# A change to a kernel

A Trainium2 kernel in raw Bass for eight cores. Each change is traced through the code before it is run; then its result is given, and at the end why.

## The inputs

From the reference program:

~~~python
kernel_name = 'mk_conv_seq_d1_conv_nchw512_6cd7ee'
_drawn_inputs = setup_inputs
def setup_inputs(seed: int = 0):
    np.random.seed(seed)
    _w = jnp.asarray
    def _rec_inputs():
        import jax
        import jax.numpy as jnp
        _gk = jax.random.key(seed)
        x = -9.26e-05 + 0.9999 * jax.random.normal(jax.random.fold_in(_gk, 1), (8, 512, 96, 96), jnp.float32)
        return x
    x = _rec_inputs()
    def _L0_conv_setup():
        import jax, jax.numpy as jnp
        import numpy as np
        C = 512
        CQK = C // 8
        key = jax.random.key(seed)
        ks = jax.random.split(key, 8)
        x = jax.random.normal(ks[0], (8, C, 96, 96), dtype=jnp.float32)
        wq = jax.random.normal(ks[1], (CQK, C), dtype=jnp.float32) * 0.02
        bq = jnp.zeros((CQK,), dtype=jnp.float32)
        wk = jax.random.normal(ks[2], (CQK, C), dtype=jnp.float32) * 0.02
        bk = jnp.zeros((CQK,), dtype=jnp.float32)
        wv = jax.random.normal(ks[3], (C, C), dtype=jnp.float32) * 0.02
        bv = jnp.zeros((C,), dtype=jnp.float32)
        gamma = jnp.ones((1,), dtype=jnp.float32) * 0.5
        return {'x': x, 'wq': wq, 'bq': bq, 'wk': wk, 'bk': bk, 'wv': wv, 'bv': bv, 'gamma': gamma}
    _L0_conv_all = _L0_conv_setup()
    _L0_conv_in = {k: v for k, v in _L0_conv_all.items() if k in ('wq', 'bq', 'wk', 'bk', 'wv', 'bv', 'gamma', )}
    del _L0_conv_all
    return {
        "x": x,
        "L0_conv_wq": _L0_conv_in["wq"],
        "L0_conv_bq": _L0_conv_in["bq"],
        "L0_conv_wk": _L0_conv_in["wk"],
        "L0_conv_bk": _L0_conv_in["bk"],
        "L0_conv_wv": _L0_conv_in["wv"],
        "L0_conv_bv": _L0_conv_in["bv"],
        "L0_conv_gamma": _L0_conv_in["gamma"],
    }
def setup_inputs(seed=0):
    import zlib
    import numpy as np
    out = dict(_drawn_inputs(seed))
    spreads = {'L0_conv_bq': (0.0, 0.299), 'L0_conv_bk': (0.0, 0.8), 'L0_conv_bv': (0.0, 0.1)}
    factors = {}
    for name, (base, spread) in spreads.items():
        noise = np.random.default_rng([zlib.crc32(name.encode()), seed]).standard_normal(out[name].shape)
        drawn = base * np.exp(spread * noise) if base else spread * noise
        out[name] = jnp.asarray(drawn.astype(out[name].dtype))
    for name, factor in factors.items():
        out[name] = (out[name] * factor).astype(out[name].dtype)
    return out
~~~

## The kernel

This version passes the check below.

~~~python
from contextlib import ExitStack
import concourse.bass as bass
from concourse import mybir
ALU = mybir.AluOpType
ACT = mybir.ActivationFunctionType
AX_X = mybir.AxisListType.X
F32 = mybir.dt.float32
F32R = mybir.dt.float32r
P = 128
def build(nc, x, x_cols, x_pix, wqk_t, bqk, wv_t, bv, gamma, out):
    C, H, W = x.shape
    CQK = wqk_t.shape[1] // 2
    KT = C // P
    L = H
    PIX = H * W
    LINES = 4
    UP = LINES * L
    COLS = W // LINES
    ROWS = H // LINES
    UNITS = COLS + ROWS
    TURNED = 5
    AHEAD = 5
    EARLY = 3
    FIRST = 2
    BLOCK = 32
    TERMS = 3
    assert H == W and 2 * CQK == P and C % P == 0 and W % LINES == 0 and UP <= 512 and LINES == KT == 4
    x_blocks = x.rearrange("(k p) h w -> p k (h w)", p=P)
    x_col_blocks = x_cols.rearrange("(k p) w h -> p k (w h)", p=P)
    out_blocks = out.rearrange("(k p) h w -> p k (h w)", p=P)
    wv_tiles = wv_t.rearrange("(k p) c -> p k c", p=P)
    with ExitStack() as ctx:
        def sb(name, shape, dt=F32, stack=ctx):
            return stack.enter_context(nc.sbuf_tensor(name, shape, dt))
        def ps(name):
            return ctx.enter_context(nc.psum_tensor(name, [P, 512], F32))
        def sem(name):
            return ctx.enter_context(nc.semaphore(name))
        with ExitStack() as columns_only:
            wqk_hi = sb("wqk_hi", [P, KT, P], F32R, columns_only)
            wqk_lo = sb("wqk_lo", [P, KT, P], F32R, columns_only)
            x_hi = sb("x_hi", [P, KT, UP], F32R, columns_only)
            x_lo = sb("x_lo", [P, KT, UP], F32R, columns_only)
            arrivals = sb("arrivals", [P, KT * C], F32, columns_only)
            q_line = sb("q_line", [CQK, UP], F32, columns_only)
            probs_turned_odd = sb("probs_turned_odd", [L, LINES, L], F32, columns_only)
            probs_odd = sb("probs_odd", [L, LINES, L], F32, columns_only)
        wv_hi = sb("wv_hi", [P, KT, C], F32R)
        wv_lo = sb("wv_lo", [P, KT, C], F32R)
        y_hi = sb("y_hi", [P, KT, UP], F32R)
        y_lo = sb("y_lo", [P, KT, UP], F32R)
        sb("beyond_columns", [P, KT * C + 3 * UP - 2 * KT * UP])
        x_in = arrivals[:, 0:KT * UP].rearrange("p (k n) -> p k n", k=KT)
        wqk_raw = arrivals[:, KT * UP:KT * (UP + P)].rearrange("p (k c) -> p k c", k=KT)
        wv_raw = arrivals[:, :].rearrange("p (k c) -> p k c", k=KT)
        y = sb("y", [P, KT, PIX])
        qk = sb("qk", [P, PIX])
        x_early = [None] + [y[:, :, t * UP:(t + 1) * UP] for t in range(1, EARLY + 1)]
        k_line = sb("k_line", [CQK, UP])
        x_turned = sb("x_turned", [L, TURNED, C])
        probs_even = sb("probs_even", [L, LINES, L])
        probs_turned_even = sb("probs_turned_even", [L, LINES, L])
        small = sb("small", [P, 2 + 2 * KT + 3 * LINES])
        bqk_col = small[:, 0:1]
        gamma_col = small[:, 1:2]
        bv_col = small[:, 2:2 + KT]
        bias_col = small[:, 2 + KT:2 + 2 * KT]
        neg_max, row_sum, row_inv = [
            small[0:L, 2 + 2 * KT + LINES * n:2 + 2 * KT + LINES * (n + 1)] for n in range(3)]
        v_ps = [ps("v_ps%d" % m) for m in range(KT)]
        y_ps = [ps("y_ps0"), ps("y_ps1"), ps("y_ps2")]
        score_banks = [ps("score_bank"), v_ps[1]]
        qk_ps = [bank[:, 0:UP] for bank in (v_ps[0], y_ps[2])]
        score_ps = [bank[0:L, 0:UP].rearrange("h (j g) -> h j g", j=LINES) for bank in score_banks]
        place = [u % 2 if u <= COLS + 1 else 0 for u in range(UNITS)]
        scores_of = [score_ps[n] for n in place]
        probs_of = [[probs_even, probs_odd][n] for n in place]
        turned_of = [[probs_turned_even, probs_turned_odd][n] for n in place]
        def unit_before(u):
            return next((n for n in range(u - 1, -1, -1) if place[n] == place[u]), None)
        y_bank = [[y_ps[0], y_ps[1], v_ps[2], v_ps[3]][line % 4] if line < W else y_ps[line % 3]
                  for line in range(W + H)]
        def line_before(line):
            return next((n for n in range(line - 1, -1, -1) if y_bank[n] is y_bank[line]), None)
        def y_tile(line):
            return y_bank[line][:, 0:KT * L].rearrange("p (k g) -> p k g", k=KT)
        wqk_in, small_in = sem("wqk_in"), sem("small_in")
        wv_in = [sem("wv_in%d" % k) for k in range(KT)]
        x_arrived = [sem("x_arrived%d" % k) for k in range(KT)]
        x_early_in = [None] + [[sem("x_early_in%d_%d" % (t, k)) for k in range(KT)] for t in range(1, EARLY + 1)]
        turned_in = [sem("turned_in%d" % n) for n in range(TURNED)]
        rest_in = [sem("rest_in0"), sem("rest_in1")]
        out_stored = sem("out_stored")
        proj_done, scores_done, mix_done = sem("proj_done"), sem("scores_done"), sem("mix_done")
        y_used, v_done = sem("y_used"), sem("v_done")
        wv_hi_done = sem("wv_hi_done")
        x_hi_done, qk_out, exp_done, row_staged, y_hi_done = (
            sem("x_hi_done"), sem("qk_out"), sem("exp_done"), sem("row_staged"), sem("y_hi_done"))
        wqk_hi_done, wqk_lo_done = sem("wqk_hi_done"), sem("wqk_lo_done")
        first_x_lo_done, bias_done = sem("first_x_lo_done"), sem("bias_done")
        max_done, inv_done, probs_done, turn_done = (
            sem("max_done"), sem("inv_done"), sem("probs_done"), sem("turn_done"))
        column_staged, out_done = sem("column_staged"), sem("out_done")
        odd_y_out, y_out = sem("odd_y_out"), sem("y_out")
        def y_taken(line):
            if line < W:
                return (odd_y_out if line % 2 else y_out), line // 2 + 1
            return y_out, W // 2 + line - W + 1
        wv_scaled, wv_lo_done = sem("wv_scaled"), sem("wv_lo_done")
        x_lo_done, y_lo_done = sem("x_lo_done"), sem("y_lo_done")
        def x_split(t, k):
            if t < FIRST:
                return first_x_lo_done, t * KT + k + 1
            return x_lo_done, (t - FIRST) * KT + k + 1
        def x_of(t):
            return x_early[t] if 1 <= t <= EARLY else x_in
        def row_pixels(row, n):
            return slice(row * W, (row + n) * W)
        def group(g):
            return row_pixels(g * LINES, LINES)
        def y_column(line):
            return y[:, :, :].rearrange("p k (h w) -> p k h w", w=W)[:, :, :, line]
        def by_columns(t, unit):
            return t.rearrange("p (h w) -> p w h", w=W)[:, unit * LINES:(unit + 1) * LINES, :]
        block = ctx.enter_context(nc.Block())
        @block.sync
        def _(sp):
            def load_x(t, k):
                if t >= 1:
                    before = t - 1 if t > EARLY + 1 else 0
                    sp.wait_ge(*x_split(before, k))
                sp.dma_start(x_in[:, k, :], x_col_blocks[:, k, t * UP:(t + 1) * UP]).then_inc(x_arrived[k], 16)
            def load_early_x(t, k):
                sp.dma_start(x_early[t][:, k, :], x_col_blocks[:, k, t * UP:(t + 1) * UP])\
                  .then_inc(x_early_in[t][k], 16)
            def load_turned(line):
                if line >= TURNED:
                    sp.wait_ge(mix_done, line - TURNED + 1)
                pixels = x_pix[:, line, :] if line < W else x_pix[line - W, :, :]
                sp.dma_start(x_turned[:, line % TURNED, :], pixels).then_inc(turned_in[line % TURNED], 16)
            def load_wv(k):
                sp.wait_ge(*x_split(COLS - 1, KT - 1))
                sp.dma_start(wv_raw[:, k, :], wv_tiles[:, k, :]).then_inc(wv_in[k], 16)
            def load_rest(g):
                sp.wait_ge(y_lo_done, (g + 1) * KT)
                sp.dma_start(y[:, :, group(g)], x_blocks[:, :, group(g)]).then_inc(rest_in[g % 2], 16)
            sp.dma_start(wqk_raw, wqk_t.rearrange("(k p) c -> p k c", p=P)).then_inc(wqk_in, 16)
            for k in range(KT):
                load_x(0, k)
            for k in range(KT - 1):
                load_early_x(1, k)
            sp.dma_start(bqk_col, bqk).then_inc(small_in, 16)
            sp.dma_start(bv_col, bv).then_inc(small_in, 16)
            sp.dma_start(gamma_col, gamma.to_broadcast([P, 1])).then_inc(small_in, 16)
            load_early_x(1, KT - 1)
            for k in range(KT):
                load_early_x(2, k)
            for n in range(LINES):
                load_early_x(3, n)
                load_turned(n)
            load_turned(LINES)
            for k in range(KT):
                load_x(EARLY + 1, k)
            for t in range(COLS):
                for j in range(LINES):
                    load_turned(t * LINES + j + TURNED)
                    if t == 0 and j == LINES - 1:
                        for k in range(KT):
                            load_x(AHEAD, k)
                    elif 1 <= t < COLS - AHEAD:
                        load_x(t + AHEAD, j)
                    if t + AHEAD == COLS + 1:
                        load_wv(j)
            for g in range(-2, ROWS):
                for j in range(LINES):
                    if g >= 0 and j == LINES - 1:
                        for m in range(KT):
                            if m % 2 == 1 or g == ROWS - 1:
                                ms = slice(m, m + 1) if g == ROWS - 1 else slice(m - 1, m + 1)
                                sp.wait_ge(out_done, g * KT + m + 1)
                                sp.dma_start(out_blocks[:, ms, group(g)],
                                             y[:, ms, group(g)]).then_inc(out_stored, 16)
                    line = (COLS + g + 2) * LINES + j + TURNED
                    if line < UNITS * LINES:
                        load_turned(line)
                    if g == 0 and j == 0:
                        load_rest(0)
                if 0 <= g < ROWS - 1:
                    load_rest(g + 1)
            sp.wait_ge(out_stored, 16 * (2 * (ROWS - 1) + KT))
        @block.tensor
        def _(pe):
            def project(t, ks=range(KT)):
                for k in ks:
                    if t >= 2 and k == 0:
                        pe.wait_ge(qk_out, t - 1)
                    for n, (w, xs) in enumerate([(wqk_hi, x_hi), (wqk_lo, x_hi), (wqk_hi, x_lo)]):
                        if t == 0 and k == 0 and n < TERMS - 1:
                            pe.wait_ge([wqk_hi_done, wqk_lo_done][n], 1)
                        if n == 0:
                            pe.wait_ge(x_hi_done, t * KT + k + 1)
                        if n == TERMS - 1:
                            pe.wait_ge(*x_split(t, k))
                        mm = pe.matmul(qk_ps[t % 2], w[:, k, :], xs[:, k, :], start=(k == 0 and n == 0),
                                       stop=(k == KT - 1 and n == TERMS - 1))
                    mm.then_inc(proj_done, 1)
            def scores(u):
                if unit_before(u) is not None:
                    pe.wait_ge(exp_done, unit_before(u) + 1)
                if u < COLS:
                    pe.wait_ge(column_staged, u + 1)
                else:
                    pe.wait_ge(row_staged, u - COLS + 1)
                for j in range(LINES):
                    line = slice(j * L, (j + 1) * L)
                    q = q_line[:, line] if u < COLS else qk[0:CQK, row_pixels((u - COLS) * LINES + j, 1)]
                    mm = pe.matmul(scores_of[u][:, j, :], q, k_line[:, line], start=True, stop=True)
                mm.then_inc(scores_done, 1)
            def mix(u, j):
                line = u * LINES + j
                if j == 0:
                    pe.wait_ge(turn_done, u + 1)
                pe.wait_ge(turned_in[line % TURNED], (line // TURNED + 1) * 16)
                if line_before(line) is not None:
                    pe.wait_ge(*y_taken(line_before(line)))
                for k in range(KT):
                    mm = pe.matmul(y_tile(line)[:, k, :], x_turned[:, line % TURNED, k * P:(k + 1) * P],
                                   turned_of[u][:, j, :], start=True, stop=True)
                mm.then_inc(mix_done, 1)
            def values(g, k, m):
                if g == 0 and k == 0 and m == 0:
                    pe.wait_ge(wv_hi_done, KT)
                    pe.wait_ge(wv_lo_done, KT)
                if k == 0 and g >= 1:
                    pe.wait_ge(out_done, (g - 1) * KT + m + 1)
                for n, (w, ys) in enumerate([(wv_hi, y_hi), (wv_lo, y_hi), (wv_hi, y_lo)]):
                    if m == 0 and n == 0:
                        pe.wait_ge(y_hi_done, g * KT + k + 1)
                    if m == 0 and n == TERMS - 1:
                        pe.wait_ge(y_lo_done, g * KT + k + 1)
                    mm = pe.matmul(v_ps[m][:, 0:UP], w[:, k, m * P:(m + 1) * P], ys[:, k, :],
                                   start=(k == 0 and n == 0), stop=(k == KT - 1 and n == TERMS - 1))
                if k == KT - 1:
                    mm.then_inc(v_done, 1)
                elif m == KT - 1:
                    mm.then_inc(y_used, 1)
            project(0)
            project(1, range(0, 2))
            scores(0)
            project(1, range(2, KT))
            project(2)
            for j in range(LINES):
                mix(0, j)
                if j == 0:
                    scores(1)
                else:
                    project(3, [j - 1])
            scores(2)
            project(3, [KT - 1])
            mix(1, 0)
            project(4, [0])
            mix(1, 1)
            project(4, range(1, KT))
            scores(3)
            mix(1, 2)
            mix(1, 3)
            for t in range(2, COLS):
                scores(t + 2)
                if t + 3 < COLS:
                    project(t + 3)
                for j in range(LINES):
                    mix(t, j)
            scores(COLS + 2)
            for u in range(COLS, COLS + 2):
                for j in range(LINES):
                    mix(u, j)
            for g in range(ROWS - 1):
                u = COLS + g + 2
                for k in range(KT):
                    for m in range(KT):
                        values(g, k, m)
                    if k == 0 and u + 1 < UNITS:
                        scores(u + 1)
                    if k >= 1 and u < UNITS:
                        mix(u, k - 1)
                if u < UNITS:
                    mix(u, LINES - 1)
            for m in range(KT):
                for k in range(KT):
                    values(ROWS - 1, k, m)
        @block.scalar
        def _(act):
            def split_x(t, k):
                if 1 <= t <= EARLY:
                    act.wait_ge(x_early_in[t][k], 16)
                else:
                    act.wait_ge(x_arrived[k], (t - EARLY + 1) * 16 if t > EARLY else 16)
                if t >= 1:
                    act.wait_ge(proj_done, (t - 1) * KT + k + 1)
                act.copy(x_hi[:, k, :], x_of(t)[:, k, :]).then_inc(x_hi_done, 1)
            def take_qk(t):
                act.wait_ge(proj_done, (t + 1) * KT)
                act.activation(by_columns(qk[:, :], t), qk_ps[t % 2].rearrange("p (w h) -> p w h", h=H), ACT.Identity,
                               bias=bqk_col).then_inc(qk_out, 1)
            def take_column(line):
                act.wait_ge(mix_done, line + 1)
                if line == 1:
                    act.wait_ge(*x_split(EARLY, KT - 1))
                act.copy(y_column(line), y_tile(line)).then_inc(odd_y_out, 1)
            def split_wv(k):
                act.wait_ge(wv_scaled, k + 1)
                act.wait_ge(proj_done, COLS * KT)
                act.copy(wv_hi[:, k, :], wv_raw[:, k, :]).then_inc(wv_hi_done, 1)
            def stage_row(g):
                act.wait_ge(scores_done, COLS + g)
                act.copy(k_line[:, :], qk[CQK:P, group(g)]).then_inc(row_staged, 1)
            def exps(u):
                act.wait_ge(max_done, u + 1)
                if unit_before(u) is not None:
                    act.wait_ge(turn_done, unit_before(u) + 1)
                for j in range(LINES):
                    e = act.activation(probs_of[u][:, j, :], scores_of[u][:, j, :], ACT.Exp, bias=neg_max[:, j:j + 1],
                                       accum_out=row_sum[:, j:j + 1])
                e.then_inc(exp_done, 1)
                if COLS - 1 <= u < UNITS - 1:
                    stage_row(u + 1 - COLS)
            def split_y(g, k):
                act.wait_ge(*y_taken(W + (g + 1) * LINES - 1))
                if g >= 1 and k < KT - 1:
                    act.wait_ge(y_used, (g - 1) * (KT - 1) + k + 1)
                elif g >= 1:
                    act.wait_ge(v_done, g * KT)
                act.copy(y_hi[:, k, :], y[:, k, group(g)]).then_inc(y_hi_done, 1)
            for t in range(4):
                for k in range(KT):
                    if t == 1 and k == KT - 1:
                        act.wait_ge(small_in, 16 * 3)
                        take_qk(0)
                    split_x(t, k)
                    if t == 2 and k == 1:
                        exps(0)
                if t == 2:
                    take_qk(1)
                if t == 3:
                    take_qk(2)
                    exps(1)
            for t in range(COLS):
                if t >= 1:
                    take_column(t * LINES - 1)
                for k in range(KT):
                    if t + 4 < COLS:
                        split_x(t + 4, k)
                    if t == 0 and k == 1:
                        take_column(1)
                if t + 3 < COLS:
                    take_qk(t + 3)
                exps(t + 2)
                if t >= 1:
                    take_column(t * LINES + 1)
                if t >= COLS - 3:
                    split_wv(t - (COLS - 3))
            take_column(W - 1)
            exps(COLS + 2)
            split_wv(KT - 1)
            act.wait_ge(wv_lo_done, KT)
            for k in range(KT):
                split_y(0, k)
            for g in range(ROWS):
                u = COLS + g + 2
                for k in range(KT):
                    if g + 1 < ROWS:
                        split_y(g + 1, k)
                    if k == 0 and u + 1 < UNITS:
                        exps(u + 1)
        @block.vector
        def _(dve):
            def split_x(t, k):
                dve.wait_ge(x_hi_done, t * KT + k + 1)
                dve.tensor_tensor(x_lo[:, k, :], x_of(t)[:, k, :], x_hi[:, k, :].bitcast(F32), ALU.subtract)\
                    .then_inc(first_x_lo_done, 1)
            def stage_column(t):
                dve.wait_ge(qk_out, t + 1)
                if t >= 1:
                    dve.wait_ge(scores_done, t)
                dve.tensor_copy(q_line[:, :].rearrange("p (w h) -> p w h", h=H), by_columns(qk[0:CQK, :], t))
                dve.tensor_copy(k_line[:, :].rearrange("p (w h) -> p w h", h=H), by_columns(qk[CQK:P, :], t))\
                   .then_inc(column_staged, 1)
            def row_max(u):
                dve.wait_ge(scores_done, u + 1)
                dve.tensor_reduce(neg_max, scores_of[u], AX_X, ALU.max, negate=True).then_inc(max_done, 1)
            def divide(u):
                dve.wait_ge(exp_done, u + 1)
                dve.reciprocal(row_inv, row_sum).then_inc(inv_done, 1)
                dve.wait_ge(inv_done, u + 1)
                dve.tensor_tensor(probs_of[u][:, :, :], probs_of[u][:, :, :],
                                  row_inv.rearrange("h (j o) -> h j o", o=1).to_broadcast([L, LINES, L]),
                                  ALU.mult).then_inc(probs_done, 1)
            def turn(u):
                if unit_before(u) is not None:
                    dve.wait_ge(mix_done, (unit_before(u) + 1) * LINES)
                dve.wait_ge(probs_done, u + 1)
                for a in range(0, L, BLOCK):
                    for b in range(0, L, BLOCK):
                        d = dve.transpose(turned_of[u][b:b + BLOCK, :, a:a + BLOCK],
                                          probs_of[u][a:a + BLOCK, :, b:b + BLOCK])
                d.then_inc(turn_done, 1)
            def take_column(line):
                dve.wait_ge(mix_done, line + 1)
                if line == 0:
                    dve.wait_ge(*x_split(EARLY, KT - 1))
                dve.tensor_copy(y_column(line), y_tile(line)).then_inc(y_out, 1)
            def add_row(line):
                if line == W:
                    dve.wait_ge(*y_taken(W - 2))
                    dve.wait_ge(*y_taken(W - 1))
                dve.wait_ge(mix_done, line + 1)
                row = y[:, :, row_pixels(line - W, 1)]
                dve.tensor_tensor(row, y_tile(line), row, ALU.add).then_inc(y_out, 1)
            def take_output(g, m):
                if m == 0:
                    dve.wait_ge(rest_in[g % 2], (g // 2 + 1) * 16)
                dve.wait_ge(v_done, g * KT + m + 1)
                rest = y[:, m, group(g)]
                dve.scalar_tensor_tensor(out=rest, in0=v_ps[m][:, 0:UP], scalar=bias_col[:, m:m + 1], in1=rest,
                                         op0=ALU.add, op1=ALU.add).then_inc(out_done, 1)
            dve.wait_ge(wqk_in, 16)
            dve.tensor_copy(wqk_hi[:, :, :], wqk_raw).then_inc(wqk_hi_done, 1)
            dve.wait_ge(wqk_hi_done, 1)
            dve.tensor_tensor(wqk_lo[:, :, :], wqk_raw, wqk_hi[:, :, :].bitcast(F32), ALU.subtract)\
                .then_inc(wqk_lo_done, 1)
            for t in range(FIRST):
                for k in range(KT):
                    if t == 1 and k == KT - 1:
                        stage_column(0)
                    split_x(t, k)
            row_max(0)
            dve.wait_ge(small_in, 16 * 3)
            dve.tensor_scalar(bias_col, bv_col, gamma_col, 2.0, ALU.mult, ALU.mult).then_inc(bias_done, 1)
            divide(0)
            turn(0)
            stage_column(1)
            row_max(1)
            stage_column(2)
            divide(1)
            for t in range(COLS):
                if t >= 2:
                    take_column(t * LINES - 2)
                    row_max(t + 2)
                turn(t + 1)
                if t == 0:
                    take_column(0)
                if t < 2:
                    row_max(t + 2)
                if t < COLS - 3:
                    stage_column(t + 3)
                take_column(t * LINES if t >= 1 else 2)
                divide(t + 2)
            take_column(W - 2)
            row_max(COLS + 2)
            turn(COLS + 1)
            for j in range(LINES):
                if j == 2:
                    divide(COLS + 2)
                add_row(W + j)
            for j in range(LINES):
                if j == 1:
                    turn(COLS + 2)
                add_row(W + LINES + j)
            dve.wait_ge(bias_done, 1)
            for g in range(ROWS):
                u = COLS + g + 2
                if u + 1 < UNITS:
                    row_max(u + 1)
                    divide(u + 1)
                if u < UNITS:
                    add_row(u * LINES)
                    add_row(u * LINES + 1)
                for m in range(KT):
                    take_output(g, m)
                if u < UNITS:
                    add_row(u * LINES + 2)
                    add_row(u * LINES + 3)
                if u + 1 < UNITS:
                    turn(u + 1)
        @block.gpsimd
        def _(pool):
            def split_x(t, k):
                pool.wait_ge(x_hi_done, t * KT + k + 1)
                pool.tensor_tensor(x_lo[:, k, :], x_of(t)[:, k, :], x_hi[:, k, :].bitcast(F32), ALU.subtract)\
                    .then_inc(x_lo_done, 1)
            def split_y(g, k):
                pool.wait_ge(y_hi_done, g * KT + k + 1)
                if g == 0 and k == 2:
                    pool.wait_ge(mix_done, (COLS + 2) * LINES)
                pool.tensor_tensor(y_lo[:, k, :], y[:, k, group(g)], y_hi[:, k, :].bitcast(F32), ALU.subtract)\
                    .then_inc(y_lo_done, 1)
            for t in range(FIRST, COLS):
                for k in range(KT):
                    split_x(t, k)
            pool.wait_ge(small_in, 16 * 3)
            for k in range(KT):
                pool.wait_ge(wv_in[k], 16)
                pool.tensor_scalar(wv_raw[:, k, :], wv_raw[:, k, :], gamma_col, None, ALU.mult).then_inc(wv_scaled, 1)
            for k in range(KT):
                pool.wait_ge(wv_hi_done, k + 1)
                pool.tensor_tensor(wv_lo[:, k, :], wv_raw[:, k, :], wv_hi[:, k, :].bitcast(F32), ALU.subtract)\
                    .then_inc(wv_lo_done, 1)
            for g in range(ROWS):
                for k in range(KT):
                    split_y(g, k)
def kernel(x, L0_conv_wq, L0_conv_bq, L0_conv_wk, L0_conv_bk, L0_conv_wv, L0_conv_bv, L0_conv_gamma):
    import numpy as np
    import concourse.bacc as bacc
    from concourse.bass_utils import run_bass_kernel_spmd
    x = np.ascontiguousarray(x)
    cores, C = x.shape[0], x.shape[1]
    images = [{"x": x[b],
               "x_cols": np.ascontiguousarray(x[b].transpose(0, 2, 1)),
               "x_pix": np.ascontiguousarray(x[b].transpose(1, 2, 0))} for b in range(cores)]
    shared = {
        "wqk_t": np.ascontiguousarray(np.concatenate([L0_conv_wq, L0_conv_wk]).T),
        "bqk": np.concatenate([L0_conv_bq, L0_conv_bk]).reshape(P, 1),
        "wv_t": np.ascontiguousarray(np.asarray(L0_conv_wv).T),
        "bv": np.ascontiguousarray(np.asarray(L0_conv_bv).reshape(C // P, P).T),
        "gamma": np.asarray(L0_conv_gamma).reshape(1, 1),
    }
    nc = bacc.Bacc("TRN2", target_bir_lowering=False, num_devices=cores, dynamic_dma_scratch_size=64)
    args = [nc.dram_tensor(n, a.shape, mybir.dt.from_np(a.dtype), kind="ExternalInput").ap()
            for n, a in {**images[0], **shared}.items()]
    out = nc.dram_tensor("out", x.shape[1:], F32, kind="ExternalOutput").ap()
    build(nc, *args, out)
    r = run_bass_kernel_spmd(nc, [{**image, **shared} for image in images], core_ids=list(range(cores)))
    return np.stack([r.results[b]["out"] for b in range(cores)])
~~~

## The check

Each version is built for the chip and then run in the instruction-level simulator with its race detector on. The run must end, and the outputs must be finite and agree with the reference within bounds. A version can fail by a data race, a semaphore race, a deadlock, NaN or inf, wrong values, a read of memory that it has not written, or a refusal by the build. The simulator fills memory that was never written with NaN and refuses most reads of bytes that still belong to an earlier tile.

## Change 1, to the kernel above

~~~diff
--- before.py
+++ after.py
@@ -42,7 +42,7 @@
             x_hi = sb("x_hi", [P, KT, UP], F32R, columns_only)
             x_lo = sb("x_lo", [P, KT, UP], F32R, columns_only)
             arrivals = sb("arrivals", [P, KT * C], F32, columns_only)
-            q_line = sb("q_line", [CQK, UP], F32, columns_only)
+            qk_line = sb("qk_line", [P, UP], F32, columns_only)
             probs_turned_odd = sb("probs_turned_odd", [L, LINES, L], F32, columns_only)
             probs_odd = sb("probs_odd", [L, LINES, L], F32, columns_only)
         wv_hi = sb("wv_hi", [P, KT, C], F32R)
@@ -56,7 +56,7 @@
         y = sb("y", [P, KT, PIX])
         qk = sb("qk", [P, PIX])
         x_early = [None] + [y[:, :, t * UP:(t + 1) * UP] for t in range(1, EARLY + 1)]
-        k_line = sb("k_line", [CQK, UP])
+        k_line = sb("k_line", [P, UP])
         x_turned = sb("x_turned", [L, TURNED, C])
         probs_even = sb("probs_even", [L, LINES, L])
         probs_turned_even = sb("probs_turned_even", [L, LINES, L])
@@ -98,6 +98,7 @@
             sem("x_hi_done"), sem("qk_out"), sem("exp_done"), sem("row_staged"), sem("y_hi_done"))
         wqk_hi_done, wqk_lo_done = sem("wqk_hi_done"), sem("wqk_lo_done")
         first_x_lo_done, bias_done = sem("first_x_lo_done"), sem("bias_done")
+        pad_zeroed = sem("pad_zeroed")
         max_done, inv_done, probs_done, turn_done = (
             sem("max_done"), sem("inv_done"), sem("probs_done"), sem("turn_done"))
         column_staged, out_done = sem("column_staged"), sem("out_done")
@@ -205,6 +206,8 @@
                                        stop=(k == KT - 1 and n == TERMS - 1))
                     mm.then_inc(proj_done, 1)
             def scores(u):
+                if u == 0:
+                    pe.wait_ge(pad_zeroed, 1)
                 if unit_before(u) is not None:
                     pe.wait_ge(exp_done, unit_before(u) + 1)
                 if u < COLS:
@@ -213,8 +216,8 @@
                     pe.wait_ge(row_staged, u - COLS + 1)
                 for j in range(LINES):
                     line = slice(j * L, (j + 1) * L)
-                    q = q_line[:, line] if u < COLS else qk[0:CQK, row_pixels((u - COLS) * LINES + j, 1)]
-                    mm = pe.matmul(scores_of[u][:, j, :], q, k_line[:, line], start=True, stop=True)
+                    q_over_k = qk_line[:, line] if u < COLS else qk[:, row_pixels((u - COLS) * LINES + j, 1)]
+                    mm = pe.matmul(scores_of[u][:, j, :], q_over_k, k_line[:, line], start=True, stop=True)
                 mm.then_inc(scores_done, 1)
             def mix(u, j):
                 line = u * LINES + j
@@ -313,7 +316,7 @@
                 act.copy(wv_hi[:, k, :], wv_raw[:, k, :]).then_inc(wv_hi_done, 1)
             def stage_row(g):
                 act.wait_ge(scores_done, COLS + g)
-                act.copy(k_line[:, :], qk[CQK:P, group(g)]).then_inc(row_staged, 1)
+                act.copy(k_line[0:CQK, :], qk[CQK:P, group(g)]).then_inc(row_staged, 1)
             def exps(u):
                 act.wait_ge(max_done, u + 1)
                 if unit_before(u) is not None:
@@ -382,8 +385,8 @@
                 dve.wait_ge(qk_out, t + 1)
                 if t >= 1:
                     dve.wait_ge(scores_done, t)
-                dve.tensor_copy(q_line[:, :].rearrange("p (w h) -> p w h", h=H), by_columns(qk[0:CQK, :], t))
-                dve.tensor_copy(k_line[:, :].rearrange("p (w h) -> p w h", h=H), by_columns(qk[CQK:P, :], t))\
+                dve.tensor_copy(qk_line[:, :].rearrange("p (w h) -> p w h", h=H), by_columns(qk[:, :], t))
+                dve.tensor_copy(k_line[0:CQK, :].rearrange("p (w h) -> p w h", h=H), by_columns(qk[CQK:P, :], t))\
                    .then_inc(column_staged, 1)
             def row_max(u):
                 dve.wait_ge(scores_done, u + 1)
@@ -494,6 +497,8 @@
                     pool.wait_ge(mix_done, (COLS + 2) * LINES)
                 pool.tensor_tensor(y_lo[:, k, :], y[:, k, group(g)], y_hi[:, k, :].bitcast(F32), ALU.subtract)\
                     .then_inc(y_lo_done, 1)
+            pool.memset(k_line[CQK:P, :], 0.0).then_inc(pad_zeroed, 1)
+            pool.wait_ge(pad_zeroed, 1)
             for t in range(FIRST, COLS):
                 for k in range(KT):
                     split_x(t, k)
~~~

### Trace

1. Hunks in order.
- `q_line` [CQK, UP] becomes `qk_line` [P, UP] in `columns_only`, 64 to 128 partitions.
- `k_line` goes from [CQK, UP] to [P, UP].
- New semaphore `pad_zeroed`.
- `scores(0)` gains `pe.wait_ge(pad_zeroed, 1)`.
- `scores` takes a 128-partition stationary operand, `qk_line[:, line]` or `qk[:, row]`, against a 128-partition `k_line[:, line]`.
- `stage_row` writes `k_line[0:CQK, :]`.
- `stage_column` copies all 128 partitions of `qk` to `qk_line`, and writes `k_line[0:CQK, :]`.
- Pool starts with a memset of `k_line[CQK:P, :]` and a wait on it.

2. Sizes. UP = 4*96 = 384, so each line buffer has 1536 bytes per partition before and after; only the partition count changes, and free bytes per partition do not. The columns-only sum in fp32 words stays 512+512+1536+1536+2048+384+384+384 = 7296. The later set is 2048+2048+1536+1536 = 7168, and `beyond_columns` is 2048+1152-3072 = 128, giving 7296 again. `y` therefore starts where it did.

3. Names. Does any use of `q_line` survive? Its uses were the allocation, the `q = ...` line in `scores` and the first copy in `stage_column`; all three are rewritten. `qk_line` is used in exactly those places. `pad_zeroed` is created among the other semaphores, before the engine blocks. The semaphore count stays below the 256 on the core, of which some are reserved.

4. Arithmetic of the new product. Stationary [128, 96]: rows 0-63 are q, rows 64-127 are k. Moving [128, 96]: rows 0-63 are k, rows 64-127 should be zero. The matmul contracts over partitions (`lhsT.T @ rhs`), so the result is q·k plus k·0. The additional terms are exact zeros provided the upper k values are finite and the pad is really zero. The output remains [96, 96] at `scores_of[u][:, j, :]`, within one bank (4*96 = 384 fp32). Each j is a single `start=True, stop=True` matmul, so clearing the bank's written bits cannot spoil an open sum. Both operands are fp32, start at partition 0 and have 128 partitions.

5. Who writes the pad? `pool.memset(k_line[CQK:P, :], 0.0).then_inc(pad_zeroed, 1)` is the first Pool instruction and waits on nothing. It covers partitions 64-127 and all 384 columns. The destination is SBUF, which GpSimd may write. Later writers of `k_line` are `stage_column` and `stage_row`, both now restricted to `0:CQK`. Had `stage_row` kept `k_line[:, :]`, its shape would disagree with the 64-partition source; `k_line[0:CQK, :]` matches `qk[CQK:P, group(g)]` at [64, 384]. `k_line` is allocated on the persistent stack, so no columns-only tensor or later tensor shares its bytes. The zeros live through unit 47.

6. Is the first read of the pad ordered? PE executes `scores(0)` first of all the units, and it opens with `pe.wait_ge(pad_zeroed, 1)`. The increment is attached to the memset itself; the Trainium skill's GPSIMD page says write completion means the data has landed in SBUF and covers all eight cores. One increment and two waits, both for 1, with no clear: no different increment can meet either wait. PE's later units come after that wait. Pool's own `wait_ge(pad_zeroed, 1)` follows its memset and is met by it, so neither wait can close a cycle.

7. `qk` upper rows in `stage_column(t)`. `take_qk(t)` writes `by_columns(qk[:, :], t)` for all 128 partitions with bias, then increments `qk_out`. `dve.wait_ge(qk_out, t + 1)` precedes the enlarged copy. For t = 0 it needs 1, for t = 12 it needs 13, for t = 23 it needs 24. Source and destination patterns are both [128, 4, 96] after the rearrange, so the copy covers all of `qk_line`. Partitions 64-127 are thus written before any PE read.

8. `column_staged` is incremented by the second copy only. Could PE read `qk_line` before the first copy lands? The two copies are consecutive on VectorE; the skill describes that queue as strict FIFO and the pipeline as emptying before the next op starts. The caveat there concerns a following op reading fresh data on the same engine; the second copy reads `qk` and writes `k_line`, not `qk_line`. Both copies remain in program order with their destinations disjoint, and the second still moves 64 partitions. The larger first copy has no more elements per partition than before, so this closes.

9. Reuse of the lines. `stage_column(t)` waits `scores_done >= t` for t ≥ 1, hence scores(t-1) has finished reading all 128 rows of both buffers. The increment sits on the last of four matmuls, and matmuls complete in program order by the skill's TensorE page. For t = 23 the wait is 23, meaning units 0 to 22 are done. That covers the newly read upper rows too.

10. Row units. `scores(24)` reads `qk[:, row_pixels(0, 1)]`, which crosses all 24 column groups. Is every upper-row pixel written? PE has waited `column_staged >= 24` for scores(23); DVE raised that after `qk_out >= 24`. All 9216 pixels on all partitions are therefore present. `stage_row(0)` waits `scores_done >= 24` before overwriting `k_line[0:64]`, and PE waits `row_staged >= 1`. For u = 47, g = 23: `scores_done >= 47`, `row_staged >= 24`. `stage_row` and PE now both read `qk[64:128]`, but two reads do not conflict, and nothing writes `qk` after `take_qk(23)`.

11. Overlay on the wider `qk_line`. In words it lies at 6144-6528. `y_lo` spans 5632-7168, so `y_lo[:, 1, :]` (6016-6400) and `y_lo[:, 2, :]` (6400-6784) cover it, now on partitions 64-127 as well. Can Pool write there while scores(23) reads? `split_y(0, 1)` waits `y_hi_done >= 2`; ACT raises that after `y_taken(W + 3)`, which DVE reaches after `mix_done >= 100`. PE issues line 99 after scores(23), so both its reads and the staging writes precede the overlay. No row unit touches `qk_line`.

12. PSUM and row tiles. Scores previously used 64 contraction rows, now 128. The output banks, `exp_done` waits and `scores_done` increments are the same, so no new bank meeting arises. fp32 contents in the pad stay 0.0; k values are ordinary projections plus a bias, so no 0·inf appears.

13. Weighing. No fault emerged: no space growth, no unwritten rows, no new cycle. The riskiest new access is PE's read of `k_line[64:128]` in the first unit, closed by `pe.wait_ge(pad_zeroed, 1)`; next is the row read of `qk[64:128]`, closed by the `column_staged` chain. The forecast is that the version passes.

Verdict before the run: it passes the check (chance of passing: 95 in 100).

### Result

The version passed the check. It also gave the right result on a Trainium2 chip.

## Why change 1 passed

A near version failed with a data race:

~~~text
RaceCondition: Serialization hazard (Pool instruction with Q7 core 0 writing SBUF partitions 64-79 then Pool instruction with Q7 core 4 writing SBUF partitions 64-79): the earlier instruction is Pool instruction #5 and engine Pool is only synchronized with Pool instructions through #4 when the current instruction issues; two Q7 cores both reading, or both writing, the same 16 SBUF partitions at the same time can corrupt data and hang the Pool engine (seen on trn2 hardware). Make the Pool engine wait for the earlier instruction's completion before it issues the current one.
Earlier instruction:
[cut]
~~~

From that version to this one:

~~~diff
--- before.py
+++ after.py
@@ -499,4 +499,5 @@
                     .then_inc(y_lo_done, 1)
             pool.memset(k_line[CQK:P, :], 0.0).then_inc(pad_zeroed, 1)
+            pool.wait_ge(pad_zeroed, 1)
             for t in range(FIRST, COLS):
                 for k in range(KT):
~~~

Weakest place: the first two Pool instructions. `pool.memset(k_line[CQK:P, :], 0.0)` starts at partition 64. Pool cores are counted from the operand's start, so core 0 writes 64-79. The following `split_x(2, 0)` writes `x_lo[:, k, :]` from partition 0, where core 4 owns 64-79. Different buffers do not help, because the hazard is two cores on the same partitions.

Nothing else orders the pair. The subtract waits `x_hi_done` at 9, which ScalarE raises after `proj_done` reaches 5. PE reaches that in `project(1, range(0, 2))`, before `scores(0)` waits for `pad_zeroed`. The Trainium skill's GPSIMD page says consecutive Pool instructions are no barrier between cores.

`pool.wait_ge(pad_zeroed, 1)` holds Pool until the memset completes. The near version lacks only that line, and its message names core 0 then core 4, both writing 64-79. The instruction text is cut, but the memset is the only Pool instruction that starts at partition 64, so #5 is the memset; the later one is a full-height instruction, likely the first subtract. The rule comes from the message, which adds that the hazard can corrupt data and hang Pool on trn2.

The trace in hindsight. The forecast was right, but the trace never raised the risk that decides it. Step 6 looks at Pool's own wait to conclude that neither wait "can close a cycle", and asks nothing about cores 0 and 4 writing 64-79. Step 13 accordingly ranks PE's pad read as the riskiest.

Step 8 is false in "the pipeline as emptying before the next op starts": the Vector engine page says an op that is not held starts earlier. The second copy is held, since its input starts at 64, quadrant 2, after an input from quadrant 0; that ends the doubt.

Recounted and sound: 7296 words, `qk_line` at 6144-6528, `y_lo` at 5632-7168, waits of 47 and 24 for the last unit. The run settles the overlay and row-read doubts for the simulator; the chip gave the right result too.

To carry over. When a Pool instruction on a partition range that does not start at 0 is put beside full-height Pool instructions, count the Q7 cores from each operand's start, and where two different cores meet on the same 16 partitions look for a Pool wait on the earlier instruction's completion.
